# A change to a kernel

A Trainium2 kernel in raw Bass. Each change is traced through the code before it is run; then its result is given, and at the end why.

## The inputs

The reference program's inputs, by name, type and shape:

~~~text
x: float32 [16, 56, 128]
ctx_1024: float32 [16, 1500, 128]
L0_attn_Wqk_t: float32 [128, 128]
L0_attn_Wv_t: float32 [128, 128]
L0_attn_Wo_t: float32 [128, 128]
L0_attn_tau_t: float32 [16, 1, 1]
L0_attn_Wqk_c: float32 [128, 128]
L0_attn_Wv_c: float32 [128, 128]
L0_attn_Wo_c: float32 [128, 128]
L0_attn_tau_c: float32 [8, 1, 1]
L0_attn_ln1_w: float32 [128]
L0_attn_ln1_b: float32 [128]
L0_attn_ln2_w: float32 [128]
L0_attn_ln2_b: float32 [128]
L0_attn_gamma1: float32 [128]
L0_attn_gamma2: float32 [128]
L0_xattn_wq: float32 [128, 128]
L0_xattn_bq: float32 [128]
L0_xattn_wk: float32 [128, 128]
L0_xattn_bk: float32 [128]
L0_xattn_wv: float32 [128, 128]
L0_xattn_bv: float32 [128]
L0_xattn_wo: float32 [128, 128]
L0_xattn_bo: float32 [128]
L0_ffn_gate_w: float32 [8, 128]
L0_ffn_wg: float32 [8, 512, 128]
L0_ffn_wu: float32 [8, 512, 128]
L0_ffn_wd: float32 [8, 128, 512]
~~~

## The kernel

This version passes the check below. Parts that the changes do not touch are left out, as marked.

~~~python
from contextlib import ExitStack
import numpy as np
import concourse.bass as bass
from concourse import mybir
F32 = mybir.dt.float32
F32R = mybir.dt.float32r
ALU = mybir.AluOpType
ACT = mybir.ActivationFunctionType
AX = mybir.AxisListType
B, N, D, S = 16, 56, 128, 1500
H, DH = 16, 8
CH, CD = 8, 16
E, I = 8, 512
EPS = 1e-5
PAIRS = B // 2
PITCH = 64
HQ = H * N
HALF = HQ // 2
# ... lines 19 to 28 left out
MATS = ["Wqk_t", "Wv_t", "Wo_t", "Wqk_c", "Wv_c", "Wo_c", "wq", "wk", "wv", "wo0", "wo1", "wo2", "wo3"]
ROWS = ["gamma1", "gamma2", "bv", "bo"]
COLS = ["ln1_w", "ln1_b", "ln2_w", "ln2_b", "bq", "bk", "tau_t", "tau_c"]
class Steps:
    def __init__(self, engine, sem):
        self.engine, self.sem, self.n = engine, sem, 0
    def mark(self, instruction):
        instruction.then_inc(self.sem, 1)
        self.n += 1
    def wait(self):
        self.engine.wait_ge(self.sem, self.n)
    def again(self, engine):
        self.engine = engine
        return self
def shape_constants():
# ... lines 44 to 47 left out
    quarter = (row[:, None] // DH % 4 == np.arange(4)[None, :]) * 1.0
    block = np.where(row[:, None] // CD == row[None, :] // CD, 0.0, OFF_BLOCK)
    before = np.broadcast_to((np.arange(E)[None, :] < np.arange(E)[:, None]) * 1.0, (128, E, E)).reshape(128, -1)
    parts = {"ident": ident, "den": den, "block": block,
             "ones": np.ones((128, 128)), "head": head, "quarter": quarter, "before": before}
# ... lines 53 to 58 left out
def build(nc, x_in, ctx_in, mats_in, rows_in, cols_in, gate_in, consts_in, const_at, wgu_in, wd_in, out):
    ctx = ExitStack()
    with ctx:
        def sb(name, shape, dt=F32):
            return ctx.enter_context(nc.sbuf_tensor(name, shape, dt))
        def sem(name):
            return ctx.enter_context(nc.semaphore(name))
        PS = ctx.enter_context(nc.psum_tensor("PS", [128, 8, 512], F32))
        X = sb("X", [128, PAIRS, D])
        mats = sb("mats", [128, len(MATS), D])
        rows = sb("rows", [128, len(ROWS), D])
        cols = sb("cols", [128, len(COLS)])
        gate = sb("gate", [128, E])
        consts = sb("consts", [128, consts_in.shape[1]])
        MAT = {n: mats[:, k, :] for k, n in enumerate(MATS)}
        ROW = {n: rows[:, k, :] for k, n in enumerate(ROWS)}
        COL = {n: cols[:, k:k + 1] for k, n in enumerate(COLS)}
        C = {n: consts[:, a:a + w] for n, (a, w) in const_at.items()}
# ... lines 77 to 82 stand in the diff
        x_loaded = sem("x_loaded")
        consts_loaded = sem("consts_loaded")
        weights_loaded = sem("weights_loaded")
        dve_steps = sem("dve_steps")
        moments_ready = sem("moments_ready")
# ... lines 88 to 94 stand in the diff
            step.wait()
# ... lines 96 to 112 stand in the diff
                body(2 * i + 1, 1, i)
                body(2 * i + 2, 0, i + 1)
            for n in range(count - 3, count):
                body(n, n % 2, n // 2)
        def exists(n, count):
            return not isinstance(n, int) or n < count
        def later(n, first):
            return not isinstance(n, int) or n >= first
        ctxT = sb("ctxT", [128, 2, S])
        k_full = sb("k_full", [128, S])
        k_hi = sb("k_hi", [128, 2, S], F32R)
        k_lo = sb("k_lo", [128, 2, S], F32R)
        max_turn = sb("max_turn", [128, 2, 128])
        values = sb("values", [KR, 2, KT, H // 2, 32])
# ... lines 127 to 143 left out
        def project_keys(pe, b, j, u, c, bank=MISC):
            if c == 0:
                pe.wait_ge(ctx_loaded[j], 16 * (u + 1))
            nc.tensor.matmul(bank[:, 0:KW], MAT["wk"], ctxT[:, j, KW * c:KW * c + KW], start=True, stop=True
                             ).then_inc(k_projected, 1)
        def project_values(pe, b, j, u, c, bank=MISC):
            if c == 0:
                pe.wait_ge(ctx_loaded[j], 16 * (u + 1))
            for t in range(4):
                k0 = KR * (4 * c + t)
                last = nc.tensor.matmul(bank[0:KR, 128 * t:128 * t + 128], ctxT[:, j, k0:k0 + KR], MAT["wv"],
# ... lines 155 to 161 left out
        def read_keys(act, b, j, u, c, bank=MISC):
# ... lines 163 to 165 left out
            k = slice(KW * c, KW * c + KW)
# ... lines 167 to 171 left out
        def split_keys(pool, b, j, u):
            if later(b, 2):
                pool.wait_ge(stack_loaded[j], 16 * STACK_DMAS * u)
            for c in range(KC):
                pool.wait_ge(k_ready, KC * b + c + 1)
                k = slice(KW * c, KW * c + KW)
                nc.gpsimd.tensor_tensor(k_lo[:, j, k], k_full[:, k], k_hi[:, j, k].bitcast(F32), ALU.subtract
                                        ).then_inc(k_lo_ready, 1)
        def read_values(dve, b, j, c, bank=MISC):
# ... lines 181 to 183 left out
            nc.vector.tensor_tensor(
                values[:, j, 4 * c:4 * c + 4, :, 0:2 * DH],
                bank[0:KR, :].rearrange("p (t g d) -> p t g d", t=4, g=H // 2),
                ROW["bv"][0:KR].rearrange("p (g d) -> p g d", g=H // 2).unsqueeze(1)
                .broadcast_to([KR, 4, H // 2, 2 * DH]), ALU.add).then_inc(v_ready, 1)
# ... lines 189 to 193 left out
        with s1:
            Z = sb1("Z", [128, PAIRS, D])
            Y = sb1("Y", [128, PAIRS, D])
            qkT = sb1("qkT", [128, PAIRS * 128])
            v_all = sb1("v_all", [N, B, D])
            coef = sb1("coef", [128, 3])
            scaled = sb1("scaled", [128, PAIRS * 128])
            squared = sb1("squared", [128, PAIRS * 128])
# ... lines 202 to 208 left out
            heads_out = sb1("heads_out", [128, 2, 2, 4 * PITCH])
            wo_quarter = sb1("wo_quarter", [128, 4, D])
            wo_scaled = sb1("wo_scaled", [128, 2, D])
            gram_left = sb1("gram_left", [128, B, D])
            gram_right = sb1("gram_right", [128, B, D])
            gram = sb1("gram", [128, B, D])
            gmin = sb1("gmin", [128, B])
            gsum = sb1("gsum", [128, B])
            z_ready = sem("z_ready")
            y_ready = sem("y_ready")
            y_turned = sem("y_turned")
# ... lines 220 to 225 stand in the diff
            v_all_ready = sem("v_all_ready")
            scaled_ready = sem("scaled_ready")
            blocks_dve = sem("blocks_dve")
            blocks_pool = sem("blocks_pool")
            logits_done = sem("logits_done")
            max_done = sem("max_done")
            shifted_ready = sem("shifted_ready")
            exp_ready = sem("exp_ready")
            sum_done = sem("sum_done")
            inverse_done = sem("inverse_done")
            probs_ready = sem("probs_ready")
# ... lines 237 to 258 left out
            def batch_block(src, p, e):
                v = src[:, :].rearrange("q (b n) -> q b n", n=PITCH)
# ... lines 261 to 263 left out
            QUARTER_MASK = C["quarter"].unsqueeze(2).broadcast_to([128, GH, N])
            with nc.Block() as block:
                @block.sync
                def _(sp):
                    sp.dma_start(X[:, :, :], x_in).then_inc(x_loaded, 16)
                    sp.dma_start(consts[:, :], consts_in).then_inc(consts_loaded, 16)
                    sp.dma_start(cols[:, :], cols_in).then_inc(consts_loaded, 16)
                    sp.dma_start(rows[:, :, :], rows_in).then_inc(consts_loaded, 16)
                    sp.dma_start(mats[:, :, :], mats_in).then_inc(weights_loaded, 16)
                    sp.dma_start(gate[:, :], gate_in).then_inc(weights_loaded, 16)
                    load_ctx(sp, 0, 0)
                    load_ctx(sp, 1, 1)
# ... lines 276 to 283 stand in the diff
                        if later(p, 2):
                            pool.wait_ge(logits_done, p - 1)
                        if later(p, 2):
                            for e in range(2):
                                nc.gpsimd.tensor_tensor(by_head(q_block[:, j, e, :]), batch_block(scaled, p, e),
                                                        QUARTER_MASK, ALU.mult)
                        for e in range(2):
                            last = nc.gpsimd.tensor_tensor(by_head(q_square[:, j, e, :]), batch_block(squared, p, e),
                                                           QUARTER_MASK, ALU.mult)
                        last.then_inc(blocks_pool, 1)
                    def scale_probs(p, j):
                        pool.wait_ge(inverse_done, p + 1)
                        tile = by_head(probs[:, p % PROBS, :])
                        nc.gpsimd.tensor_tensor(tile, tile, row_sum[:, j, :].unsqueeze(2).broadcast_to([128, H, N]), ALU.mult
                                                ).then_inc(probs_ready, 1)
                    for p in range(2):
# ... lines 300 to 305 stand in the diff
                        if p + 1 < PAIRS:
                            scale_probs(p + 1, (p + 1) % 2)
                    nc.gpsimd.memset(gram_left[:, :, :], -0.5).then_inc(left_filled, 1)
                    layernorm_power(pool, 2)
                    nc.gpsimd.memset(max_turn[:, :, :], 0.0)
                    split_keys(pool, 0, 0, 0)
# ... lines 312 to 317 stand in the diff
                        nc.scalar.activation(T[:, c * 512:(c + 1) * 512], PS[:, c, :], ACT.Identity,
# ... lines 319 to 335 stand in the diff
                            h0 = 8 * a + 4 * c
                            last = nc.scalar.copy(probsT[:, p % 2, h0:h0 + 4, :],
                                                  PS[0:N, 4 + c, :].rearrange("p (h n) -> p h n", h=4))
                        last.then_inc(turned_copied[a], 1)
                    def copy_heads(p):
                        act.wait_ge(pv1_done, p + 1)
                        nc.scalar.copy(heads_out[:, p % 2, :, :], HEADS.rearrange("p (e n) -> p e n", e=2)
                                       ).then_inc(pv1_copied, 1)
                    for p in range(PAIRS):
                        copy_turned(p, 0)
                        if p >= 1:
                            copy_heads(p - 1)
                        if p + 2 < PAIRS:
                            exp(p + 2)
                        copy_turned(p, 1)
                    copy_heads(PAIRS - 1)
                    for c in range(KC):
                        read_keys(act, 0, 0, 0, c)
                    for c in range(2):
                        act.wait_ge(y_turned, c + 3)
                        once = PS[:, c, :].rearrange("p (b n) -> p b n", n=PITCH).unsqueeze(2)
                        nc.scalar.activation(T2[:, 8 * c:8 * c + 8, :, :], once.broadcast_to([128, B // 2, 2, PITCH]),
                                             ACT.Identity, bias=COL["ln2_b"], scale=COL["ln2_w"]).then_inc(y_copied, 1)
                    for c in range(4):
                        act.wait_ge(qkc_projected, c + 1)
                        r = slice(PITCH, 2 * PITCH)
# ... lines 362 to 364 left out
                    for c in range(2):
                        act.wait_ge(vc_projected, c + 1)
                        nc.scalar.copy(qkT[:, c * 512:(c + 1) * 512], PS[:, 6 + c, :]).then_inc(vc_ready, 1)
                    for c in range(2):
                        act.wait_ge(gram_shift, c + 1)
                        for g in range(8 * c, 8 * c + 8):
                            last = nc.scalar.activation(gram[:, g, :], gram[:, g, :], ACT.Exp, bias=gmin[:, g:g + 1],
                                                        scale=-1.0, accum_out=gsum[:, g:g + 1])
                        last.then_inc(gram_exp, 1)
                    for c in range(2):
                        act.wait_ge(mixed, c + 1)
                        nc.scalar.copy(gram[:, 8 * c:8 * c + 8, :],
                                       PS[:, 2 * c:2 * c + 2, :].rearrange("p a (b d) -> p (a b) d", b=4)
                                       ).then_inc(mixed_copied, 1)
                @block.vector
                def _(dve):
# ... lines 381 to 399 stand in the diff
                                                           QUARTER_MASK, ALU.mult)
                        last.then_inc(blocks_dve, 1)
                    def by_group(tile):
                        return tile.rearrange("p (g h) -> p g h", g=GROUPS)
                    def shift(p, j):
                        dve.wait_ge(logits_done, p + 1)
                        logits = PS[:, 0:GROUPS, 0:GW].rearrange("p g (h n) -> p g h n", h=GH)
                        nc.vector.tensor_reduce(out=by_group(row_max[:, j, :]), in_=logits, axis=AX.X, op=ALU.max
                                                ).then_inc(max_done, 1)
                        dve.wait_ge(max_done, p + 1)
                        if p >= PROBS:
                            dve.wait_ge(turned, 4 * (p - PROBS + 1))
                        nc.vector.tensor_tensor(
                            probs[:, p % PROBS, :].rearrange("p (g h n) -> p g h n", g=GROUPS, h=GH), logits,
                            by_group(row_max[:, j, :]).unsqueeze(3).broadcast_to([128, GROUPS, GH, N]), ALU.subtract
                            ).then_inc(shifted_ready, 1)
                    def normalise(p, j):
                        dve.wait_ge(exp_ready, p + 1)
                        tile = by_head(probs[:, p % PROBS, :])
                        nc.vector.tensor_reduce(out=row_sum[:, j, :], in_=tile, axis=AX.X, op=ALU.add).then_inc(sum_done, 1)
                        dve.wait_ge(sum_done, p + 1)
                        nc.vector.reciprocal(row_sum[:, j, :], row_sum[:, j, :]).then_inc(inverse_done, 1)
# ... lines 422 to 439 stand in the diff
                                                ).then_inc(out1_added, 1)
                    for p in range(PAIRS):
                        if p + 1 < PAIRS:
                            normalise(p + 1, (p + 1) % 2)
                        if p >= 2:
# ... lines 445 to 450 stand in the diff
                    layernorm(dve, step, 2, Z, Y, y_ready)
                    step.mark(nc.vector.tensor_tensor(X[:, :, :], X[:, :, :], Z[:, :, :], ALU.add))
                    dve.wait_ge(left_filled, 1)
                    step.mark(nc.vector.memset(gram_left[PITCH // 2:PITCH, :, :], 0.0))
                    step.wait()
                    for c in range(4):
                        dve.wait_ge(qkc_projected, c + 1)
                        for side, r in ((gram_right, PITCH), (gram_left, N)):
                            last = nc.vector.tensor_copy(side[0:r, 4 * c:4 * c + 4, :],
                                                         PS[0:r, 2 + c, :].rearrange("p (b d) -> p b d", b=4))
                        last.then_inc(upper_ready, 1)
                    mask = C["block"].unsqueeze(1).broadcast_to([128, 8, D])
                    for c in range(2):
                        part = gram[:, 8 * c:8 * c + 8, :]
                        dve.wait_ge(gram_done, c + 1)
                        step.mark(nc.vector.scalar_tensor_tensor(
                            part, PS[:, 2 * c:2 * c + 2, :].rearrange("p a (b d) -> p (a b) d", b=4), coef[:, 2:3], mask,
                            ALU.mult, ALU.add))
                        step.wait()
                        nc.vector.tensor_reduce(out=gmin[:, 8 * c:8 * c + 8], in_=part, axis=AX.X, op=ALU.min
                                                ).then_inc(gram_shift, 1)
                    for c in range(2):
                        part, total = gram[:, 8 * c:8 * c + 8, :], gsum[:, 8 * c:8 * c + 8]
                        dve.wait_ge(gram_exp, c + 1)
                        step.mark(nc.vector.reciprocal(total, total))
                        step.wait()
                        nc.vector.tensor_tensor(part, part, total.unsqueeze(2).broadcast_to([128, 8, D]), ALU.mult
# ... lines 478 to 481 left out
                    for c in range(2):
                        dve.wait_ge(outc_done, c + 1)
                        nc.vector.tensor_tensor(X[:, 4 * c:4 * c + 4, :], X[:, 4 * c:4 * c + 4, :],
                                                PS[:, 4 + c, :].rearrange("p (b d) -> p b d", b=4), ALU.add
# ... lines 486 to 488 left out
                @block.tensor
                def _(pe):
                    def turn_tokens(number):
                        for c in range(2):
                            pe.wait_ge(y_ready, 2 * number + c + 1)
                            for p in range(4):
                                last = nc.tensor.transpose(PS[:, c, 128 * p:128 * p + 128], Y[:, 4 * c + p, :], C["ident"])
                            last.then_inc(y_turned, 1)
                    pe.wait_ge(consts_loaded, 48)
                    turn_tokens(0)
# ... lines 499 to 507 stand in the diff
                            mm.then_inc(v1_projected, 1)
                    def logit_products(p, j):
                        if not later(p, 2):
                            pe.wait_ge(blocks_dve, p + 1)
                        pe.wait_ge(blocks_pool, p + 1)
                        if later(p, 1):
                            pe.wait_ge(shifted_ready, p)
                        for g in range(GROUPS):
                            r = slice(32 * g, 32 * g + 32)
                            for e in range(2):
                                rows_ = slice(PITCH * e, PITCH * e + PITCH)
                                tokens = slice(128 * p + PITCH * e, 128 * p + PITCH * e + PITCH)
                                nc.tensor.matmul(PS[rows_, g, 0:GW], qkT[r, tokens],
                                                 q_block[r, j, e, :], start=True, stop=False)
                    def logit_squares(p, j):
                        for g in range(GROUPS):
                            r = slice(32 * g, 32 * g + 32)
                            for e in range(2):
                                last = nc.tensor.matmul(PS[PITCH * e:PITCH * e + PITCH, g, 0:GW],
                                                        C["ones"][r, 0:PITCH], q_square[r, j, e, :], start=False, stop=True)
                        last.then_inc(logits_done, 1)
                    def turn_probs(p, a):
# ... lines 530 to 535 left out
                        for h in range(8):
                            last = nc.tensor.transpose(PS[0:N, 4 + h // 4, 128 * (h % 4):128 * (h % 4) + 128],
                                                       probs[:, p % PROBS, (8 * a + h) * N:(8 * a + h + 1) * N], C["ident"])
                            if h % 4 == 3:
                                last.then_inc(turned, 1)
                    def attend(p):
                        pe.wait_ge(turned_copied[1], p + 1)
                        if p >= 1:
                            pe.wait_ge(pv1_copied, p)
                        for e in range(2):
                            for k in range(4):
                                last = nc.tensor.matmul(
                                    PS[32 * k:32 * k + 32, 6, 256 * e:256 * e + 256], v_all[:, 2 * p + e, 32 * k:32 * k + 32],
                                    probsT[:, p % 2, 4 * k:4 * k + 4, PITCH * e:PITCH * e + PITCH], start=True, stop=True)
# ... lines 550 to 556 stand in the diff
                                last = nc.tensor.matmul(PS[PITCH * e:PITCH * e + PITCH, 7, 0:D],
                                                        heads_out[:, p % 2, e, PITCH * k:PITCH * k + PITCH],
                                                        wo_quarter[:, k, :], start=(k == 0), stop=(k == 3))
                        last.then_inc(out1_done, 1)
# ... lines 561 to 568 stand in the diff
                            logit_squares(p + 2, p % 2)
                        turn_probs(p, 0)
                        if p >= 1:
                            attend(p - 1)
                        turn_probs(p, 1)
                        if p >= 1:
                            project_heads(p - 1)
                    attend(PAIRS - 1)
                    project_heads(PAIRS - 1)
                    pe.wait_ge(out1_added, PAIRS)
                    first_keys(pe, 0)
                    turn_tokens(1)
                    pe.wait_ge(y_copied, 4)
                    for b in range(B):
                        twice = T2[:, b, :, :].rearrange("p a n -> p (a n)")
                        mm = nc.tensor.matmul(PS[:, 2 + b // 4, 128 * (b % 4):128 * (b % 4) + 128], twice, MAT["Wqk_c"],
# ... lines 585 to 588 left out
                    for c in range(2):
                        nc.tensor.matmul(PS[:, 6 + c, :], MAT["Wv_c"], T2[:, 8 * c:8 * c + 8, 0, :], start=True, stop=True
                                         ).then_inc(vc_projected, 1)
                    for b in range(B):
                        if b % 4 == 0:
                            pe.wait_ge(squares_ready, b // 4 + 1)
                            pe.wait_ge(upper_ready, b // 4 + 1)
                        r = slice(0, PITCH + N)
                        mm = nc.tensor.matmul(PS[:, b // 4, 128 * (b % 4):128 * (b % 4) + 128], gram_left[r, b, :],
                                              gram_right[r, b, :], start=True, stop=True)
                        if b % 8 == 7:
                            mm.then_inc(gram_done, 1)
# ... lines 601 to 606 stand in the diff
                            last = nc.tensor.matmul(PS[:, g // 4, 128 * (g % 4):128 * (g % 4) + 128], gram[:, g, :],
                                                    wo_scaled[:, 1, :], start=True, stop=True)
                        last.then_inc(mixed, 1)
                    pe.wait_ge(mixed_copied, 2)
                    pe.wait_ge(vc_ready, 2)
                    for c in range(2):
                        for p in range(4 * c, 4 * c + 4):
                            for e in range(2):
                                last = nc.tensor.matmul(
                                    PS[PITCH * e:PITCH * e + PITCH, 4 + c, 128 * (p % 4):128 * (p % 4) + 128],
                                    qkT[:, 128 * p + PITCH * e:128 * p + PITCH * e + PITCH], gram[:, 2 * p + e, :],
# ... lines 618 to 621 left out
        w_gate_up = sb("w_gate_up", [128, 2, 2 * I])
        w_down = sb("w_down", [128, 2, IT, D])
# ... lines 624 to 634 left out
        with s2:
# ... lines 636 to 641 left out
            HALF_TILES = [slice(0, -(-HALF // 128)), slice(-(-HALF // 128), QT7)]
# ... lines 643 to 676 left out
            Y2 = q_all[:, :].rearrange("p (a d) -> p a d", a=PAIRS)
# ... lines 678 to 714 left out
            with nc.Block() as block:
                @block.sync
                def _(sp):
                    def load_stack(b, j):
# ... lines 719 to 722 left out
                        for q, part in enumerate((k_hi, k_lo, k_hi)):
                            for g in range(GROUPS):
                                sp.dma_start(k_stack[32 * q:32 * q + 32, j, g, :].bitcast(F32),
                                             part[32 * g:32 * g + 32, j, :].bitcast(F32)).then_inc(stack_loaded[j], 16)
                    def load_copies():
                        sp.wait_ge(q_split, 2)
                        for q, part in enumerate((q_hi[:, :].bitcast(F32), q_hi[:, :].bitcast(F32), q_all[:, :])):
                            for g in range(GROUPS):
                                sp.dma_start(q_copies[32 * q:32 * q + 32, g, :, :].bitcast(F32),
                                             part[32 * g:32 * g + 32].rearrange("p (b n) -> p b n", n=PITCH)
# ... lines 733 to 763 left out
                def _(pool):
                    nc.gpsimd.memset(ones_row, 1.0).then_inc(ones_ready, 1)
                    layernorm_power(pool, 3)
                    split_keys(pool, 1, 1, 0)
                    def blocks(b, j):
                        q = q_hi[:, :].bitcast(F32).rearrange("p (b n) -> p b n", n=PITCH)[:, bass.ds(b, 1), 0:N]
                        nc.gpsimd.tensor_tensor(q_block_hi[:, j, :].rearrange("p (h n) -> p h n", h=H),
                                                q.broadcast_to([128, H, N]),
                                                C["head"].unsqueeze(2).broadcast_to([128, H, N]), ALU.mult
                                                ).then_inc(q_blocks, 1)
                    def stack_queries(b, j):
                        lay = [SHIFT_ROW, GROUPS, GH, N]
                        own = C["quarter"][0:SHIFT_ROW, :].unsqueeze(1).unsqueeze(3).broadcast_to(lay)
                        nc.gpsimd.tensor_tensor(
                            q_stack[0:SHIFT_ROW, j, :].rearrange("p (g h n) -> p g h n", g=GROUPS, h=GH),
                            q_copies[:, :, bass.ds(b, 1), :].bitcast(F32).broadcast_to(lay), own, ALU.mult
# ... lines 780 to 796 left out
                def _(act):
                    for c in range(KC):
                        read_keys(act, 1, 1, 0, c)
                    for c in range(2):
                        act.wait_ge(y2_turned, c + 1)
                        nc.scalar.copy(T[:, c * 512:(c + 1) * 512], PS[:, c, :]).then_inc(y2_copied, 1)
                    def negate_rows(b, j, u, a):
# ... lines 804 to 806 left out
                        r = slice(0, HALF_TILES[a].stop - HALF_TILES[a].start)
                        nc.scalar.mul(neg_rows[r, j, a, :], turn_bank(b, a)[r, 0:128], -1.0).then_inc(rows_ready, 1)
                    def exps(b, t):
# ... lines 810 to 812 left out
                        nc.scalar.activation(P[:, t % RING, :].rearrange("p (a n) -> p a n", a=2),
                                             PS[0:KR, 2 * (t % 2):2 * (t % 2) + 2, 0:HALF], ACT.Exp).then_inc(p_ready, 1)
                    def copy_sums(b):
                        act.wait_ge(pv_done, KT * (b + 1))
                        act.wait_ge(o_scaled, b + 1)
                        nc.scalar.copy(heads_sum[:, :], OSUM).then_inc(o_copied, 1)
# ... lines 819 to 833 left out
                def _(dve):
                    step = steps_of["dve"].again(dve)
                    layernorm(dve, step, 3, X, Y2, y2_ready)
                    dve.wait_ge(y2_ready, 2)
                    nc.vector.tensor_tensor(X[:, :, :], X[:, :, :], ROW["bo"].unsqueeze(1).broadcast_to([128, PAIRS, D]),
                                            ALU.add).then_inc(o_scaled, 1)
                    projected = PS[:, 2:4, :].rearrange("p a n -> p (a n)")
                    for c, part in enumerate((slice(0, 2 * PITCH), slice(2 * PITCH, B * PITCH))):
                        dve.wait_ge(q_projected, c + 1)
                        step.mark(nc.vector.tensor_scalar(q_all[:, part], projected[:, part], COL["bq"], DH ** -0.5,
                                                          ALU.add, ALU.mult))
                        step.wait()
                        step.mark(nc.vector.tensor_copy(q_hi[:, part], q_all[:, part]))
                        step.wait()
                        nc.vector.tensor_tensor(q_all[:, part], q_all[:, part], q_hi[:, part].bitcast(F32), ALU.subtract
                                                ).then_inc(q_split, 1)
                    def take_max(b, j, n):
                        dve.wait_ge(max_scored, QT7 * KC * b + n + 1)
                        nc.vector.tensor_reduce(out=chunk_max[:, n // KC, n % KC:n % KC + 1],
                                                in_=PS[:, max_bank(b, n), 0:KW], axis=AX.X, op=ALU.max
                                                ).then_inc(max_taken, 1)
                    def join_max(b, a):
# ... lines 856 to 859 left out
                        nc.vector.tensor_reduce(out=max_turn[:, a, 0:tiles.stop - tiles.start], in_=chunk_max[:, tiles, :],
                                                axis=AX.X, op=ALU.max).then_inc(max_ready, 1)
# ... lines 862 to 867 left out
                    def invert(b, a):
                        half = slice(2 * N * a, 2 * N * a + 2 * N)
                        dve.wait_ge(den_done, b + 1)
                        nc.vector.reciprocal(heads_out2[:, half], DEN[:, half]).then_inc(den_inverted, 1)
                    def scale_heads(b):
                        dve.wait_ge(den_inverted, 2 * b + 2)
                        nc.vector.tensor_tensor(heads_out2[:, :], heads_out2[:, :], heads_sum[:, :], ALU.mult
                                                ).then_inc(o_scaled, 1)
                    def residual(b, j, u):
                        dve.wait_ge(out_done, b + 1)
                        r = slice(PITCH * j, PITCH * j + N)
                        nc.vector.tensor_tensor(X[r, bass.ds(u, 1), :], X[r, bass.ds(u, 1), :],
                                                OUT2[r, :].unsqueeze(1), ALU.add).then_inc(x2_ready, 1)
# ... lines 881 to 905 left out
                    residual(B - 1, 1, PAIRS - 1)
                @block.tensor
                def _(pe):
                    pe.wait_ge(v_ready, KC)
                    first_keys(pe, 1)
                    for c in range(2):
                        pe.wait_ge(y2_ready, c + 1)
                        for p in range(4):
                            last = nc.tensor.transpose(PS[:, c, 128 * p:128 * p + 128], Y2[:, 4 * c + p, :], C["ident"])
                        last.then_inc(y2_turned, 1)
                    for c in range(2):
                        pe.wait_ge(y2_copied, c + 1)
                        nc.tensor.matmul(PS[:, 2 + c, :], MAT["wq"], T[:, c * 512:(c + 1) * 512], start=True, stop=True
# ... lines 919 to 938 left out
                    def turn_max(b, a):
# ... lines 940 to 944 left out
                        nc.tensor.transpose(turn_bank(b, a)[:, 0:128], max_turn[:, a, :], C["ident"]).then_inc(max_turned, 1)
# ... lines 946 to 975 left out
                    def denominators(b):
                        pe.wait_ge(o_copied, b + 1)
                        nc.tensor.matmul(DEN, C["den"], heads_sum[:, :], start=True, stop=True
                                         ).then_inc(den_done, 1)
                    def project_out(b, j):
                        pe.wait_ge(o_scaled, b + 2)
                        take_bank(BANK_OF["out", 0], (x2_ready, b + 1))
                        for n in range(4):
                            last = nc.tensor.matmul(OUT2[PITCH * j:PITCH * j + N, :], heads_out2[:, N * n:N * n + N],
                                                    MAT[f"wo{n}"], start=(n == 0), stop=(n == 3))
# ... lines 986 to 1044 left out
        with s3:
            UNITS = 2 * IT
            Y3 = sb3("Y3", [128, PAIRS, D])
# ... lines 1048 to 1098 left out
            with nc.Block() as block:
                @block.sync
                def _(sp):
                    sp.wait_ge(y3_ready, 2)
                    for b, n, tile, row, size in moves:
                        r0 = PITCH * (b % 2) + n
                        sp.dma_start(X3[row:row + size, tile, :], X[r0:r0 + size, b // 2, :]).then_inc(moved, 16)
# ... lines 1106 to 1119 left out
                def _(pool):
                    def split(e, j):
                        pool.wait_ge(w_rounded, e + 1)
                        nc.gpsimd.tensor_tensor(w_lo[:, j, :], w_gate_up[:, j, :], w_hi[:, j, :].bitcast(F32), ALU.subtract
                                                ).then_inc(w_split, 1)
                    layernorm_power(pool, 4)
# ... lines 1126 to 1131 left out
                def _(act):
                    def round_weights(e, j, u):
# ... lines 1134 to 1136 left out
                        nc.scalar.copy(w_hi[:, j, :], w_gate_up[:, j, :]).then_inc(w_rounded, 1)
                    act.wait_ge(x2_ready, B)
                    round_weights(0, 0, 0)
                    for c in range(2):
                        act.wait_ge(y3_turned, c + 1)
                        rows_, part = slice(c * HALF, (c + 1) * HALF), PS[:, c, :].rearrange("p (b n) -> p b n", n=PITCH)
                        for dst in (T_hi, T3):
                            last = nc.scalar.copy(dst[:, rows_].rearrange("p (b n) -> p b n", n=N), part[:, :, 0:N])
                        last.then_inc(y3_copied, 1)
                    def period(e, j, u):
                        for k in range(UNITS):
# ... lines 1148 to 1152 left out
                            if k == 3 and isinstance(e, int) and e == 0:
                                act.wait_ge(route_shifted, 1)
                                nc.scalar.activation(weight[:, :, :], weight[:, :, :], ACT.Exp).then_inc(route_exp, 1)
# ... lines 1156 to 1159 left out
                def _(dve):
                    step = steps_of["dve"].again(dve)
                    dve.wait_ge(x2_ready, B)
                    layernorm(dve, step, 4, X, Y3, y3_ready)
                    dve.wait_ge(y3_copied, 2)
                    for c in range(2):
                        part = slice(c * HALF, (c + 1) * HALF)
                        nc.vector.tensor_tensor(T_lo[:, part], T3[:, part], T_hi[:, part].bitcast(F32), ALU.subtract
                                                ).then_inc(*((summed, FREE_BANKS) if c == 0 else (t_split, 1)))
                    def route(k):
                        all_pairs = [128, TT, E, E]
                        if k == 0:
                            dve.wait_ge(routed, 1)
                            step.mark(nc.vector.tensor_copy(logit[:, :, :],
                                                            PS[:, 7, 0:TT * E].rearrange("p (a e) -> p a e", e=E)))
                            step.wait()
                            nc.vector.tensor_reduce(out=best[:, :], in_=logit[:, :, :], axis=AX.X, op=ALU.max)
# ... lines 1177 to 1179 left out
                            step.mark(nc.vector.tensor_tensor(ties[:, :, :, :], other, own, ALU.is_equal))
                        if k == 1:
                            step.wait()
                            nc.vector.tensor_tensor(weight[:, :, :], logit[:, :, :],
                                                    best[:, :].unsqueeze(2).broadcast_to([128, TT, E]), ALU.subtract
                                                    ).then_inc(route_shifted, 1)
                            before = C["before"].rearrange("p (e f) -> p e f", e=E).unsqueeze(1).broadcast_to(all_pairs)
                            step.mark(nc.vector.tensor_tensor(ties[:, :, :, :], ties[:, :, :, :], before, ALU.mult))
                        if k == 2:
                            step.wait()
                            step.mark(nc.vector.tensor_tensor(beats[:, :, :, :], beats[:, :, :, :], ties[:, :, :, :], ALU.add))
                        if k == 3:
                            step.wait()
                            step.mark(nc.vector.tensor_reduce(out=rank[:, :, :], in_=beats[:, :, :, :], axis=AX.X, op=ALU.add))
                        if k == 5:
                            step.wait()
                            dve.wait_ge(route_exp, 1)
                            step.mark(nc.vector.scalar_tensor_tensor(weight[:, :, :], rank[:, :, :], 2.0, weight[:, :, :],
                                                                     ALU.is_lt, ALU.mult))
                            step.wait()
                            step.mark(nc.vector.tensor_reduce(out=weight_sum[:, :], in_=weight[:, :, :], axis=AX.X, op=ALU.add))
                        if k == 6:
                            step.wait()
                            step.mark(nc.vector.reciprocal(weight_sum[:, :], weight_sum[:, :]))
                        if k == 7:
                            step.wait()
                            step.mark(nc.vector.tensor_tensor(weight[:, :, :], weight[:, :, :],
                                                              weight_sum[:, :].unsqueeze(2).broadcast_to([128, TT, E]), ALU.mult))
                            step.wait()
                            dve.wait_ge(moved, 16 * len(moves))
                    def add_outputs(e, j, half):
# ... lines 1211 to 1217 left out
                        for p in half_tiles(half):
                            last = nc.vector.scalar_tensor_tensor(
                                X3[:, p, :], PS[:, 4 + 2 * j + half, 128 * (p % 4):128 * (p % 4) + 128],
                                weight_now[:, j, p:p + 1], X3[:, p, :], ALU.mult, ALU.add)
                        last.then_inc(summed, 1)
                    def period(e, j, u):
                        for k in range(UNITS):
# ... lines 1225 to 1227 left out
                            nc.vector.tensor_tensor(
                                hidden[:, j, t, c * HALF:(c + 1) * HALF], gated[:, k % 2, :], PS[:, 2 + k % 2, 0:HALF],
                                ALU.mult).then_inc(hidden_ready, 1)
# ... lines 1231 to 1238 left out
                def _(pe):
                    for c in range(2):
                        pe.wait_ge(y3_ready, c + 1)
                        for p in range(4):
                            last = nc.tensor.transpose(PS[:, c, 128 * p:128 * p + 128], Y3[:, 4 * c + p, :], C["ident"])
# ... lines 1244 to 1265 left out
                    def period(e, j, u):
                        down_turn[0] = u if j == 1 else u - 1
                        pe.wait_ge(w_split, e + 1)
                        for k in range(UNITS):
# ... lines 1270 to 1272 left out
                            for side, done in ((0, gate_done), (1, up_done)):
                                w = slice(I * side + 128 * t, I * side + 128 * t + 128)
                                bank = PS[:, 2 * side + k % 2, 0:HALF]
                                hi, lo = (part[:, c * HALF:(c + 1) * HALF] for part in (T_hi, T_lo))
# ... lines 1277 to 1285 left out
def lay_out(a):
    a = {k: np.asarray(v) for k, v in a.items()}
    f = np.float32
    x = np.zeros((128, PAIRS, D), f)
    for e in range(2):
        x[PITCH * e:PITCH * e + N] = a["x"][e::2].transpose(1, 0, 2)
    wo_t = a["L0_xattn_wo"].T.reshape(2, 4, 2, DH, D)
# ... lines 1293 to 1297 left out
    mats = [a["L0_attn_" + n] for n in MATS[:6]] + [a["L0_xattn_" + n].T for n in MATS[6:9]] + list(wo)
# ... lines 1299 to 1306 left out
    return {"x_in": x, "ctx_in": np.ascontiguousarray(a["ctx_1024"].transpose(0, 2, 1)), "mats_in": mats, "rows_in": rows,
            "cols_in": np.ascontiguousarray(cols), "gate_in": np.ascontiguousarray(a["L0_ffn_gate_w"].T),
# ... lines 1309 to 1321 left out
~~~

## The check

Each version is built for the chip and then run in the instruction-level simulator with its race detector on. The run must end, and the outputs must be finite and agree with the reference within bounds. A version can fail by a data race, a semaphore race, a deadlock, NaN or inf, wrong values, a read of memory that it has not written, or a refusal by the build. The simulator fills memory that was never written with NaN and refuses most reads of bytes that still belong to an earlier tile. The race detector takes semaphore waits and drains, with what follows from them, as order. Queue order serves between TensorE's matmuls and transposes, except in the row-tile case below; on another engine it does not order a compute instruction's write after an earlier compute instruction's read, whatever the distance. It also counts as data races, when nothing orders them, two engines on one PSUM bank and 32-partition quadrant, reads included; two matmuls from different row tiles of one tiling mode into one bank and quadrant; and two Pool instructions in which different Q7 cores both read or both write the same 16 partitions, the cores being counted from each operand's start partition. A wait on an engine's compute instruction covers its earlier compute instructions. Most reads of SBUF or PSUM bytes last written under another tensor's name are refused, padding included.

## Change 1, to the kernel above

~~~diff
--- before.py
+++ after.py
@@ -77,6 +77,7 @@
         stats = sb("stats", [128, PAIRS, 6])
         moments = sb("moments", [128, PAIRS, 2])
         rstd = sb("rstd", [128, PAIRS])
+        rstd_once = sb("rstd_once", [128, PAIRS])
         minus_half = sb("minus_half", [128, PAIRS])
         T = sb("T", [128, PAIRS * 128])
         Tb = T[:, :].rearrange("p (b n) -> p b n", n=PITCH)
@@ -88,7 +89,13 @@
         eps_added = sem("eps_added")
         rstd_ready = sem("rstd_ready")
         steps_of = {}
-        def layernorm(dve, step, number, src, dst, ready):
+        def normed(dst, src, scale, ready):
+            for p in range(PAIRS):
+                last = nc.vector.tensor_scalar(dst[:, p, :], src[:, p, :], moments[:, p, 0:1], scale[:, p:p + 1],
+                                               ALU.subtract, ALU.mult)
+                if p % (PAIRS // 2) == PAIRS // 2 - 1:
+                    last.then_inc(ready, 1)
+        def take_moments(step, src):
             for p in range(PAIRS):
                 last = nc.vector.bn_stats(out=stats[:, p, :], in_=src[:, p, :])
             step.mark(last)
@@ -96,17 +103,17 @@
             for p in range(PAIRS):
                 last = nc.vector.bn_aggr(out=moments[:, p, :], in_=stats[:, p, :])
             last.then_inc(moments_ready, 1)
+        def layernorm(dve, step, number, src, dst, ready):
+            take_moments(step, src)
             dve.wait_ge(rstd_ready, number + 1)
-            for p in range(PAIRS):
-                last = nc.vector.tensor_scalar(dst[:, p, :], src[:, p, :], moments[:, p, 0:1], rstd[:, p:p + 1],
-                                               ALU.subtract, ALU.mult)
-                if p % (PAIRS // 2) == PAIRS // 2 - 1:
-                    last.then_inc(ready, 1)
+            normed(dst, src, rstd, ready)
+        def power(pool, number, dst, factor, added):
+            nc.gpsimd.tensor_scalar(dst[:, :], moments[:, :, 1], factor, added, ALU.mult, ALU.add).then_inc(eps_added, 1)
+            pool.wait_ge(eps_added, number + 2)
+            nc.gpsimd.tensor_tensor(dst[:, :], dst[:, :], minus_half[:, :], ALU.pow).then_inc(rstd_ready, 1)
         def layernorm_power(pool, number):
-            pool.wait_ge(moments_ready, number + 1)
-            nc.gpsimd.tensor_scalar(rstd[:, :], moments[:, :, 1], EPS, None, ALU.add).then_inc(eps_added, 1)
-            pool.wait_ge(eps_added, number + 2)
-            nc.gpsimd.tensor_tensor(rstd[:, :], rstd[:, :], minus_half[:, :], ALU.pow).then_inc(rstd_ready, 1)
+            pool.wait_ge(moments_ready, number)
+            power(pool, number, rstd, 1.0, EPS)
         def pipelined(engine, body, count):
             body(0, 0, 0)
             with engine.Fori(0, (count - 4) // 2) as i:
@@ -220,6 +227,7 @@
             y_copied = sem("y_copied")
             coef_ready = sem("coef_ready")
             wo_ready = sem("wo_ready")
+            wo_scaled_ready = sem("wo_scaled_ready")
             qk_projected = sem("qk_projected")
             qk_read = sem("qk_read")
             v1_projected = sem("v1_projected")
@@ -276,8 +284,9 @@
                 @block.gpsimd
                 def _(pool):
                     nc.gpsimd.memset(minus_half[:, :], -0.5).then_inc(eps_added, 1)
-                    layernorm_power(pool, 0)
-                    layernorm_power(pool, 1)
+                    pool.wait_ge(moments_ready, 1)
+                    power(pool, 0, rstd, 1.0 + EPS, EPS * EPS)
+                    power(pool, 1, rstd_once, 1.0, EPS)
                     pool.wait_ge(consts_loaded, 48)
                     pool.wait_ge(scaled_ready, 1)
                     def blocks(p, j):
@@ -300,6 +309,7 @@
                         blocks(p, p)
                     blocks(2, 0)
                     scale_probs(0, 0)
+                    pool.wait_ge(scaled_ready, 2)
                     for p in range(PAIRS):
                         if p + 3 < PAIRS:
                             blocks(p + 3, (p + 1) % 2)
@@ -312,6 +322,8 @@
                     nc.gpsimd.memset(values[:, :, :, :, :], 1.0).then_inc(cleared, 1)
                 @block.scalar
                 def _(act):
+                    act.wait_ge(eps_added, 1)
+                    nc.scalar.activation(gsum[:, 0:1], minus_half[:, 0:1], ACT.Exp)
                     act.wait_ge(consts_loaded, 48)
                     for c in range(2):
                         act.wait_ge(y_turned, c + 1)
@@ -319,17 +331,22 @@
                                              bias=COL["ln1_b"], scale=COL["ln1_w"]).then_inc(y_copied, 1)
                     for c in range(2):
                         act.wait_ge(qk_projected, c + 1)
-                        nc.scalar.copy(qkT[:, c * 512:(c + 1) * 512], PS[:, 2 + c, :]).then_inc(qk_read, 1)
+                        nc.scalar.copy(qkT[:, c * 512:(c + 1) * 512], PS[:, 6 + c, :]).then_inc(qk_read, 1)
                     act.wait_ge(qk_read, 2)
                     def exp(p):
                         act.wait_ge(shifted_ready, p + 1)
                         nc.scalar.activation(probs[:, p % PROBS, :], probs[:, p % PROBS, :], ACT.Exp).then_inc(exp_ready, 1)
-                    for c in range(4):
-                        act.wait_ge(v1_projected, c + 1)
-                        nc.scalar.copy(v_all[:, 4 * c:4 * c + 4, :],
-                                       PS[0:N, 4 + c, :].rearrange("p (b d) -> p b d", b=4)).then_inc(v_all_ready, 1)
                     for p in range(2):
+                        for c in range(2 * p, 2 * p + 2):
+                            act.wait_ge(v1_projected, c + 1)
+                            nc.scalar.copy(v_all[:, 4 * c:4 * c + 4, :],
+                                           PS[0:N, 4 + c, :].rearrange("p (b d) -> p b d", b=4)).then_inc(v_all_ready, 1)
                         exp(p)
+                    act.wait_ge(wo_scaled_ready, 1)
+                    for k in range(4):
+                        last = nc.scalar.activation(wo_quarter[:, k, :], wo_scaled[:, 0, :], ACT.Copy,
+                                                    scale=C["quarter"][:, k:k + 1])
+                    last.then_inc(wo_ready, 1)
                     def copy_turned(p, a):
                         for c in range(2):
                             act.wait_ge(turned, 4 * p + 2 * a + c + 1)
@@ -381,19 +398,25 @@
                     step = Steps(dve, dve_steps)
                     steps_of["dve"] = step
                     dve.wait_ge(x_loaded, 16)
-                    layernorm(dve, step, 0, X, Z, z_ready)
-                    dve.wait_ge(z_ready, 2)
-                    layernorm(dve, step, 1, Z, Y, y_ready)
+                    take_moments(step, X)
+                    dve.wait_ge(rstd_ready, 1)
+                    normed(Y, X, rstd, y_ready)
+                    dve.wait_ge(rstd_ready, 2)
+                    normed(Z, X, rstd_once, z_ready)
                     dve.wait_ge(consts_loaded, 48)
                     nc.vector.tensor_scalar(coef[:, 0:1], COL["tau_t"], 2.0 / DH ** 0.5, None, ALU.mult)
                     nc.vector.tensor_scalar(coef[:, 1:2], COL["tau_t"], -1.0 / DH ** 0.5, None, ALU.mult)
                     nc.vector.tensor_scalar(coef[:, 2:3], COL["tau_c"], -2.0 / N ** 0.5, None, ALU.mult
                                             ).then_inc(coef_ready, 1)
                     dve.wait_ge(coef_ready, 1)
-                    dve.wait_ge(qk_read, 2)
-                    nc.vector.tensor_scalar(scaled[:, :], qkT[:, :], coef[:, 0:1], None, ALU.mult)
-                    nc.vector.scalar_tensor_tensor(squared[:, :], qkT[:, :], coef[:, 1:2], qkT[:, :], ALU.mult, ALU.mult
-                                                   ).then_inc(scaled_ready, 1)
+                    def scale_tokens(c):
+                        part = slice(c * 512, (c + 1) * 512)
+                        dve.wait_ge(qk_read, c + 1)
+                        nc.vector.scalar_tensor_tensor(squared[:, part], qkT[:, part], coef[:, 1:2], qkT[:, part],
+                                                       ALU.mult, ALU.mult)
+                        nc.vector.tensor_scalar(scaled[:, part], qkT[:, part], coef[:, 0:1], None, ALU.mult
+                                                ).then_inc(scaled_ready, 1)
+                    scale_tokens(0)
                     def blocks(p, j):
                         for e in range(2):
                             last = nc.vector.tensor_tensor(by_head(q_block[:, j, e, :]), batch_block(scaled, p, e),
@@ -422,18 +445,14 @@
                     dve.wait_ge(scaled_ready, 1)
                     for p in range(2):
                         blocks(p, p)
-                        if p == 1:
-                            dve.wait_ge(weights_loaded, 32)
-                            nc.vector.tensor_tensor(wo_scaled[:, 0, :], MAT["Wo_t"], ROW["gamma1"], ALU.mult)
-                            step.mark(nc.vector.tensor_tensor(wo_scaled[:, 1, :], MAT["Wo_c"], ROW["gamma2"], ALU.mult))
-                            step.wait()
-                            for k in range(4):
-                                last = nc.vector.tensor_scalar(wo_quarter[:, k, :], wo_scaled[:, 0, :],
-                                                               C["quarter"][:, k:k + 1], None, ALU.mult)
-                            last.then_inc(wo_ready, 1)
                     shift(0, 0)
+                    scale_tokens(1)
                     shift(1, 1)
+                    dve.wait_ge(weights_loaded, 32)
+                    nc.vector.tensor_tensor(wo_scaled[:, 0, :], MAT["Wo_t"], ROW["gamma1"], ALU.mult
+                                            ).then_inc(wo_scaled_ready, 1)
                     normalise(0, 0)
+                    dve.wait_ge(z_ready, 2)
                     def add_heads(p):
                         dve.wait_ge(out1_done, p + 1)
                         nc.vector.tensor_tensor(Z[:, p, :], Z[:, p, :], OUT1, ALU.add
@@ -445,6 +464,9 @@
                             add_heads(p - 2)
                         if p + 2 < PAIRS:
                             shift(p + 2, p % 2)
+                        if p + 2 == PAIRS:
+                            nc.vector.tensor_tensor(wo_scaled[:, 1, :], MAT["Wo_c"], ROW["gamma2"], ALU.mult
+                                                    ).then_inc(wo_scaled_ready, 1)
                     for p in range(PAIRS - 2, PAIRS):
                         add_heads(p)
                     dve.wait_ge(out1_added, PAIRS)
@@ -499,9 +521,9 @@
                     pe.wait_ge(weights_loaded, 32)
                     for c in range(2):
                         pe.wait_ge(y_copied, c + 1)
-                        nc.tensor.matmul(PS[:, 2 + c, :], MAT["Wqk_t"], T[:, c * 512:(c + 1) * 512], start=True, stop=True
+                        nc.tensor.matmul(PS[:, 6 + c, :], MAT["Wqk_t"], T[:, c * 512:(c + 1) * 512], start=True, stop=True
                                          ).then_inc(qk_projected, 1)
-                    for b in range(B):
+                    def project_tokens(b):
                         mm = nc.tensor.matmul(PS[0:N, 4 + b // 4, 128 * (b % 4):128 * (b % 4) + 128], Tb[:, b, 0:N],
                                               MAT["Wv_t"], start=True, stop=True)
                         if b % 4 == 3:
@@ -550,7 +572,9 @@
                         last.then_inc(pv1_done, 1)
                     def project_heads(p):
                         pe.wait_ge(pv1_copied, p + 1)
-                        if p >= 1:
+                        if p == 0:
+                            pe.wait_ge(wo_ready, 1)
+                        else:
                             pe.wait_ge(out1_added, p)
                         for k in range(4):
                             for e in range(2):
@@ -561,8 +585,11 @@
                     for p in range(2):
                         logit_products(p, p)
                         logit_squares(p, p)
+                        if p == 1:
+                            pe.wait_ge(qk_read, 2)
+                        for b in range(8 * p, 8 * p + 8):
+                            project_tokens(b)
                     pe.wait_ge(v_all_ready, 4)
-                    pe.wait_ge(wo_ready, 1)
                     for p in range(PAIRS):
                         if p + 2 < PAIRS:
                             logit_products(p + 2, p % 2)
@@ -601,6 +628,7 @@
                     pe.wait_ge(vc_ready, 2)
                     for c in range(2):
                         project_values(pe, 0, 0, 0, c, (SPARE, MISC)[c])
+                    pe.wait_ge(wo_scaled_ready, 2)
                     for c in range(2):
                         pe.wait_ge(gram_ready, c + 1)
                         for g in range(8 * c, 8 * c + 8):
~~~

### Trace

1. The diff, in order.
 - New SBUF tensor `rstd_once`, [128, 8] F32, 32 bytes per partition.
 - `layernorm` is split into `take_moments` and `normed`. `layernorm_power` is split, with `power` as its arithmetic, and its moments wait goes from `number + 1` to `number`.
 - New semaphore `wo_scaled_ready`.
 - Pool: one moments wait, then two `power` calls. Later a `scaled_ready` 2 wait before the main loop.
 - ACT: a dummy Exp into `gsum[:, 0:1]`, qk copies from banks 6 and 7, v copies interleaved with `exp`, and `wo_quarter` built here.
 - DVE: Y and Z both normalised from X; `scaled`/`squared` in halves; `wo_scaled` slots at two places; `z_ready` wait moved.
 - PE: qk into banks 6 and 7, `project_tokens` after each of the first two logits, the `wo_ready` wait moved to `project_heads(0)`, a `wo_scaled_ready` 2 wait before mixing.

2. Does Y keep its value? Formerly Z = (x-m)(v+EPS)^-0.5, whose mean is 0 and variance v/(v+EPS). The second norm multiplies by (v/(v+EPS)+EPS)^-0.5. The product is (v + EPS·v + EPS²)^-0.5, which is exactly factor `1.0 + EPS`, added `EPS * EPS`. A zero padding row has v = 0, giving (1e-10)^-0.5 = 1e5, finite, times 0. Z uses `rstd_once` with 1.0 and EPS. Values agree.

3. Semaphore counts of the norms.
 - `eps_added`: memset 1, power 0 reaches 2 (waits 2), power 1 reaches 3 (waits 3), then numbers 2, 3, 4 wait 4, 5, 6 and meet them.
 - `moments_ready`: the first `take_moments` gives 1; norms 2, 3, 4 give 2, 3, 4, and `pool.wait_ge(moments_ready, number)` asks just these.
 - `rstd_ready`: 1 and 2 from the pair, then 3, 4, 5 against `number + 1`.
 - `y_ready` reaches 2 from the first `normed`, as `turn_tokens(0)` asks, and 4 for `turn_tokens(1)`.

4. Can `rstd` or `moments` be overwritten under a reader? Number 2 writes `rstd` on Pool after `moments_ready` 2, a DVE increment later than both `normed` calls, so their reads are covered. DVE rewrites `moments` after `dve.wait_ge(z_ready, 2)`, which covers its own earlier reads; Pool's reads are covered by `rstd_ready` 2. `normed(Y, ...)` reads moments behind `rstd_ready` 1, which follows Pool's wait on `moments_ready`. Closed.

5. The dummy Exp: `minus_half` is written by the memset, and `act.wait_ge(eps_added, 1)` precedes the read. Later `accum_out=gsum[...]` rewrites that column on ACT; `act.wait_ge(qk_read, 2)` is met by later ACT copies and so covers the dummy. The operands are SBUF, fp32, one column.

6. Banks 6 and 7. `turn_tokens(0)` fills 0 and 1; the ACT reads them while PE writes qk into 6, a different bank. Logits use banks 0 to 3, `GROUPS` being four quarters of 128 rows. Logit 0 overwrites 0 and 1 after PE has waited `y_copied` 2. `project_tokens(0..7)` writes 4 and 5; b = 8 to 15 writes 6 and 7. Could that meet ACT's qk reads? `if p == 1: pe.wait_ge(qk_read, 2)` stands first. ACT then reads bank 4 with PE on 5, 6 and 7 or 0 to 3, and bank 5 with PE on 6 and 7 or 0 to 3. Later `turn_probs` (4, 5), `attend` (6) and `project_heads` (7) come after `pe.wait_ge(v_all_ready, 4)`. Logit row tiles 32g go each to its own bank g; the interleaved v products span all 128 rows in other banks.

7. Halves of the tokens: 512 columns hold pairs 0 to 3. `scale_tokens(0)` waits `qk_read` 1 and marks `scaled_ready` on its second instruction, which covers `squared`. DVE and Pool blocks 0, 1 and Pool block 2 lie in half 0. Pool waits `scaled_ready` 2 before `blocks(3, 1)`; pair 4, the first in half 1, comes later. PE reads `qkT` of half 1 only for pair 4 onward, after its own `qk_read` 2 wait. `scale_tokens(1)` writes columns 512 to 1023 while others read below 512: disjoint.

8. Is there a cycle at the start? PE: logit 0 needs `blocks_dve` 1 and `blocks_pool` 1, both from half 0. DVE then shifts pair 0 at `logits_done` 1. PE meanwhile projects tokens 0..7, giving `v1_projected` 2; logit 1 needs `shifted_ready` 1. `scale_tokens(1)` needs `qk_read` 2, made by ACT before any v copy. ACT copies v 0, 1, runs `exp(0)`, then needs `v1_projected` 4, which PE issues after logit 1. `shift(1, 1)` needs `logits_done` 2. DVE then makes `wo_scaled_ready` 1, for which ACT waits after `exp(1)`. Pool's `scale_probs(0, 0)` needs `inverse_done` 1 from `normalise(0, 0)`, which follows; its `scaled_ready` 2 is earlier in DVE order. PE's `v_all_ready` 4 comes before `exp(1)`. No cycle.

9. Weights. Slot 0 of `wo_scaled` is written after DVE's `weights_loaded` 32 and the earlier `consts_loaded` 48. ACT reads it behind `wo_scaled_ready` 1 and reads `C["quarter"]` behind its own 48. The quarter factors are 0 or 1, so moving the product to ACT changes no value; the Trainium skill's ScalarE page lets scale be a [128,1] per-partition operand. Four writes precede `wo_ready`, and `project_heads(0)` waits it before the first `wo_quarter` read; later pairs follow in PE order.
 Slot 1 is written at p = 6, the one trip with `p + 2 == PAIRS`, raising the count to 2. PE waits 2 before the first `wo_scaled[:, 1, :]` matmul, and ACT never reads that slot. Both increments are DVE's, in order.

10. The removed waits. `step.wait()` in the old wo block disappears, but `Steps.n` counts actual marks, so later values stay matched. Before `add_heads(0)` changes Z, `z_ready` 2 has been waited, covering the Z write and the reads of X. `layernorm(..., 2, Z, Y, ...)` starts after `out1_added` 8, and PE's Y transposes lie far behind that chain. The middle trip p = 3 shifts pair 5 behind `logits_done` 6 with its old waits kept.

11. No fault was found. The riskiest new access is the write of token products into banks 6 and 7 just after qk used them; `pe.wait_ge(qk_read, 2)` closes it. The next is pair 4 on half 1, closed by `pool.wait_ge(scaled_ready, 2)`. The forecast is that the version passes.

Verdict before the run: it passes the check (chance of passing: 90 in 100).

### Result

The version passed the check. It also gave the right result on a Trainium2 chip.

## Why change 1 passed

A near version failed with a data race:

~~~text
PsumBankConflict: PSUM bank conflict (core 0): PE WRITE(PS) and the earlier Activation READ(PS) both use PSUM bank 3, partitions 0-31, and nothing orders them: the earlier instruction is Activation instruction #5 and engine PE is only synchronized with Activation instructions through #4.
Prior Instruction I-148 : ACT TensorCopy wait:S[qk_projected]>=2 out=[dt.float32@qkT_set+512:[[1024, 128], [1, 512]]] in=[dt.float32@PS_set+1536:[[4096, 128], [1, 512]]]  update:S[qk_read]++1
[cut]
~~~

From that version to this one:

~~~diff
--- before.py
+++ after.py
@@ -332,5 +332,5 @@
                     for c in range(2):
                         act.wait_ge(qk_projected, c + 1)
-                        nc.scalar.copy(qkT[:, c * 512:(c + 1) * 512], PS[:, 2 + c, :]).then_inc(qk_read, 1)
+                        nc.scalar.copy(qkT[:, c * 512:(c + 1) * 512], PS[:, 6 + c, :]).then_inc(qk_read, 1)
                     act.wait_ge(qk_read, 2)
                     def exp(p):
@@ -522,5 +522,5 @@
                     for c in range(2):
                         pe.wait_ge(y_copied, c + 1)
-                        nc.tensor.matmul(PS[:, 2 + c, :], MAT["Wqk_t"], T[:, c * 512:(c + 1) * 512], start=True, stop=True
+                        nc.tensor.matmul(PS[:, 6 + c, :], MAT["Wqk_t"], T[:, c * 512:(c + 1) * 512], start=True, stop=True
                                          ).then_inc(qk_projected, 1)
                     def project_tokens(b):
@@ -586,4 +586,6 @@
                         logit_products(p, p)
                         logit_squares(p, p)
+                        if p == 1:
+                            pe.wait_ge(qk_read, 2)
                         for b in range(8 * p, 8 * p + 8):
                             project_tokens(b)
~~~

The easiest place to break it was the qk copy in PSUM. The kernel before the change projected qk into banks 2 and 3, which the logits also use (`PS[rows_, g, 0:GW]`). There, `dve.wait_ge(qk_read, 2)` came before `scaled` and so before any block, so both copies were finished before logit 0. The change splits the scaling: `dve.wait_ge(qk_read, c + 1)` lets `scale_tokens(0)` release the blocks after one copy.

The near version kept banks 2 and 3. Its message names ACT I-148 (`S[qk_projected]>=2`, `PS_set+1536`, so 1536/512 = bank 3), Activation #5, with PE synchronized only through #4: dummy Exp, two `T` activations, first qk copy. The PE instruction is not printed; it is likely logit 0's g = 3 matmul.

This version uses `PS[:, 6 + c, :]`, clear of logit banks 0 to 3. Banks 6 and 7 are next written by `project_tokens(8)` to `project_tokens(15)`, behind `pe.wait_ge(qk_read, 2)`. The version with banks 6 and 7 but without that wait was not run. The deciding rule, one engine at a time per bank and 32-partition quadrant, is in the message and in the Trainium skill's PSUM page.

The trace in hindsight. The forecast was right, by the right cause. Step 6 decided it: qk in banks 6 and 7, logits in 0 to 3, and `pe.wait_ge(qk_read, 2)` before the token products reach 6 and 7 (4 + 8//4 = 6, 4 + 15//4 = 7). Step 7 records that half-0 blocks need only `qk_read` 1, which is what exposed bank 3 in the near version. Step 6 takes `GROUPS` as four; its definition is left out, though the 32-row slices of 128 rows and the message's bank 3 agree with it. The pass settles the semaphore counts, the start-up order and the algebra of step 2 for the tested inputs.

To carry over. When a wait for all of a copy is split into halves, list what the full wait also ordered, PSUM bank reuse by another engine included, and check each such bank for a remaining wait or a new place.
